# A change to a kernel

A Trainium2 kernel in Tile. Each change is traced through the code before it is run; then its result is given, and at the end why.

## The inputs

From the reference program:

~~~python
kernel_name = 'mk_hybrid_d1_jaxref_r8_3c020f'
~~~

The reference program's inputs, by name, type and shape:

~~~text
L0_attn_a_hidden_states: float32 [4, 512, 128]
L0_attn_a_rms1_w: float32 [128]
L0_attn_a_rms2_w: float32 [128]
L0_attn_a_in_proj_w: float32 [128, 512]
L0_attn_a_conv_w: float32 [256, 1, 4]
L0_attn_a_conv_b: float32 [256]
L0_attn_a_x_proj_w: float32 [256, 96]
L0_attn_a_dt_proj_w: float32 [64, 256]
L0_attn_a_dt_proj_b: float32 [256]
L0_attn_a_A_log: float32 [256, 16]
L0_attn_a_D_skip: float32 [256]
L0_attn_a_out_proj_w: float32 [256, 128]
L0_attn_a_router_w: float32 [128, 8]
L0_attn_a_Wg: float32 [8, 128, 512]
L0_attn_a_Wu: float32 [8, 128, 512]
L0_attn_a_Wd: float32 [8, 512, 128]
L0_attn_b_W_dq: float32 [64, 128]
L0_attn_b_W_uq: float32 [128, 64]
L0_attn_b_W_dkv: float32 [64, 128]
L0_attn_b_W_uk: float32 [128, 64]
L0_attn_b_W_uv: float32 [128, 64]
L0_attn_b_W_o: float32 [128, 128]
L0_ffn_w_gate: int32 [384, 128]
L0_ffn_w_up: int32 [384, 128]
L0_ffn_w_down: int32 [128, 384]
~~~

## The kernel

This version passes the check below.

~~~python
from contextlib import ExitStack
import concourse.bass as bass
import concourse.tile as tile
from concourse import mybir
from concourse.masks import make_identity
from concourse._compat import with_exitstack
F32 = mybir.dt.float32
I32 = mybir.dt.int32
BF16 = mybir.dt.bfloat16
AF = mybir.ActivationFunctionType
ALU = mybir.AluOpType
AX = mybir.AxisListType
PSUM = bass.MemoryType.PSUM
P = 128
B, L, C = 4, 512, 128
NT = L // P
EI, NS, KW, DTR = 256, 16, 4, 64
NE = EI // P
NEXP, FF = 8, 512
NFC = FF // P
HID = 384
NHC = HID // P
NH, HS, KVL = 16, 8, 64
NG = 4
EPS = 1e-5
BIG = 3.0e38
@with_exitstack
def block_kernel(ctx, tc, x, rms1_w, rms2_w, in_proj_w, conv_w, conv_b, x_proj_w,
                 dt_proj_w, dt_proj_b, A_log, D_skip, out_proj_w, router_w, Wg, Wu, Wd,
                 W_dq, W_dqT, W_uqT, W_dkvT, W_uk, W_uv, W_oT, w_gateT, w_upT, w_downT, out):
    nc = tc.nc
    const = ctx.enter_context(tc.tile_pool(name="const", bufs=1))
    keep = ctx.enter_context(tc.tile_pool(name="keep", bufs=B))
    small = ctx.enter_context(tc.tile_pool(name="small", bufs=4))
    experts = ExitStack()
    wpool = experts.enter_context(tc.tile_pool(name="experts", bufs=1))
    xs = []
    for b in range(B):
        xt = keep.tile([P, NT, C], F32, tag="x", name=f"x{b}")
        nc.sync.dma_start(xt, x[b].rearrange("(t p) c -> p t c", p=P))
        xs.append(xt)
    def load(name, shape, src, eng=None, dt=F32, pool=const):
        t = pool.tile(shape, dt, tag=name, name=name)
        (eng or nc.sync).dma_start(t, src)
        return t
    def column(v, n):
        return v.rearrange("(c p o) -> p c o", p=P, o=1)
    r1w = load("r1w", [P, 1, 1], column(rms1_w, 1), nc.scalar)
    w_in = load("w_in", [P, 2 * EI], in_proj_w, nc.scalar)
    cw = load("cw", [P, NE, KW], conv_w.rearrange("(c p) o k -> p c (o k)", p=P), nc.scalar)
    cb = load("cb", [P, NE, 1], column(conv_b, NE), nc.scalar)
    w_xp = load("w_xp", [P, NE, DTR + 2 * NS], x_proj_w.rearrange("(c p) m -> p c m", p=P), nc.scalar)
    w_dt = load("w_dt", [DTR, EI], dt_proj_w, nc.scalar)
    dtb = load("dtb", [P, NE, 1], column(dt_proj_b, NE), nc.scalar)
    A = load("A", [P, NE, NS], A_log.rearrange("(c p) n -> p c n", p=P), nc.scalar)
    Dk = load("Dk", [P, NE, 1], column(D_skip, NE), nc.scalar)
    w_op = load("w_op", [P, NE, C], out_proj_w.rearrange("(c p) m -> p c m", p=P))
    r2w = load("r2w", [P, 1, 1], column(rms2_w, 1))
    w_rt = load("w_rt", [P, NEXP], router_w)
    wg_m = load("wg_m", [P, NEXP, FF], Wg.rearrange("e p f -> p e f"), pool=wpool)
    wu_m = load("wu_m", [P, NEXP, FF], Wu.rearrange("e p f -> p e f"), pool=wpool)
    wd_m = load("wd_m", [P, NEXP, NFC, C], Wd.rearrange("e (c p) m -> p e c m", p=P), pool=wpool)
    ig = load("ig", [P, HID], w_gateT, dt=I32)
    iu = load("iu", [P, HID], w_upT, dt=I32)
    idn = load("idn", [P, NHC, C], w_downT.rearrange("(c p) m -> p c m", p=P), dt=I32)
    w_qk = const.tile([P, 2 * KVL], F32, tag="w_qk", name="w_qk")
    nc.sync.dma_start(w_qk[:, 0:KVL], W_dqT)
    nc.sync.dma_start(w_qk[:, KVL : 2 * KVL], W_dkvT)
    w_dq = load("w_dq", [KVL, C], W_dq)
    w_uq = load("w_uq", [KVL, C], W_uqT)
    w_uk = load("w_uk", [P, KVL], W_uk)
    w_uv = load("w_uv", [P, KVL], W_uv)
    w_o = load("w_o", [P, C], W_oT)
    ident = const.tile([P, P], F32, tag="ident", name="ident")
    make_identity(nc, ident)
    cmask = const.tile([P, P], F32, tag="cmask", name="cmask")
    nc.gpsimd.memset(cmask, 0.0)
    nc.gpsimd.affine_select(
        out=cmask, in_=cmask, pattern=[[-1, P]],
        compare_op=ALU.is_ge, fill=-BIG, base=0, channel_multiplier=1,
    )
    cmaskT = const.tile([P, P], F32, tag="cmaskT", name="cmaskT")
    nc.gpsimd.memset(cmaskT, 0.0)
    nc.gpsimd.affine_select(
        out=cmaskT, in_=cmaskT, pattern=[[1, P]],
        compare_op=ALU.is_ge, fill=-BIG, base=0, channel_multiplier=-1,
    )
    rank_i = const.tile([P, NEXP], I32, tag="rank_i", name="rank_i")
    nc.gpsimd.iota(rank_i, pattern=[[-1, NEXP]], base=NEXP, channel_multiplier=0)
    rank = const.tile([P, NEXP], F32, tag="rank", name="rank")
    nc.vector.tensor_copy(rank, rank_i)
    fwg = const.tile([P, HID], F32, tag="fwg", name="fwg")
    fwu = const.tile([P, HID], F32, tag="fwu", name="fwu")
    fwd = const.tile([P, NHC, C], F32, tag="fwd", name="fwd")
    def rsqrt(v, n):
        r = small.tile([P, n], F32, tag=f"rs{n}", name="rs_r")
        t = small.tile([P, n], F32, tag=f"rt{n}", name="rs_t")
        nc.vector.tensor_scalar(
            t.bitcast(I32), v.bitcast(I32), 1, None, ALU.logical_shift_right
        )
        nc.vector.tensor_scalar(
            r.bitcast(I32), t.bitcast(I32), -1.0, float(0x5F3759DF), ALU.mult, ALU.add
        )
        for _ in range(4):
            nc.vector.tensor_tensor(t, r, r, ALU.mult)
            nc.vector.scalar_tensor_tensor(t, t, -0.5, v, ALU.mult, ALU.mult)
            nc.vector.scalar_tensor_tensor(r, t, 1.5, r, ALU.add, ALU.mult)
        return r
    def moments(src):
        mv = small.tile([P, NT, 2], F32, tag="mv", name="mv")
        st = small.tile([P, NT, 6], F32, tag="st", name="st")
        for t in range(NT):
            nc.vector.bn_stats(st[:, t, :], src[:, t, :])
        for t in range(NT):
            nc.vector.bn_aggr(mv[:, t, :], st[:, t, :])
        return mv
    def layernorm(dst, src):
        mv = moments(src)
        v = small.tile([P, NT], F32, tag="v", name="ln_v")
        nc.vector.tensor_scalar(v, mv[:, :, 1], EPS, None, ALU.add)
        r = rsqrt(v, NT)
        for t in range(NT):
            nc.vector.tensor_scalar(
                dst[:, t, :], src[:, t, :], mv[:, t, 0:1], r[:, t : t + 1], ALU.subtract, ALU.mult
            )
    def rmsnorm(dst, src):
        mv = moments(src)
        v = small.tile([P, NT], F32, tag="v", name="rms_v")
        nc.vector.tensor_tensor(v, mv[:, :, 0], mv[:, :, 0], ALU.mult)
        nc.vector.scalar_tensor_tensor(v, v, EPS, mv[:, :, 1], ALU.add, ALU.add)
        r = rsqrt(v, NT)
        for t in range(NT):
            nc.vector.tensor_scalar(dst[:, t, :], src[:, t, :], r[:, t : t + 1], None, ALU.mult)
    def transposed(ps, dst, src, scale=None):
        pt = ps.tile([P, L], F32, tag="mm", name="pt")
        for t in range(NT):
            nc.tensor.transpose(pt[:, t * P : (t + 1) * P], src[:, t, :], ident)
        if scale is None:
            nc.scalar.copy(dst, pt)
        else:
            nc.scalar.activation(dst, pt, AF.Copy, scale=scale)
    hsT = [keep.tile([P, L], F32, tag="hsT", name=f"hsT{b}") for b in range(B)]
    base = [keep.tile([P, NT, C], F32, tag="base", name=f"base{b}") for b in range(B)]
    gates = [keep.tile([P, NT, NEXP], F32, tag="gates", name=f"gates{b}") for b in range(B)]
    nc.scalar.activation(A, A, AF.Exp)
    nc.vector.tensor_scalar(A, A, -1.0, None, ALU.mult)
    with ExitStack() as first:
        w1 = first.enter_context(tc.tile_pool(name="s1", bufs=1))
        w2 = first.enter_context(tc.tile_pool(name="s2", bufs=2))
        w3 = first.enter_context(tc.tile_pool(name="s3", bufs=3))
        ps_b = first.enter_context(tc.tile_pool(name="ps_b", bufs=2, space=PSUM))
        ps_y = first.enter_context(tc.tile_pool(name="ps_y", bufs=1, space=PSUM))
        ps = first.enter_context(tc.tile_pool(name="ps_m", bufs=2, space=PSUM))
        h0, xi, sz, dbc, delta, du = {}, {}, {}, {}, {}, {}
        def front(b):
            h0[b] = h = w2.tile([P, NT, C], F32, tag="h0", name=f"h0_{b}")
            layernorm(h, xs[b])
            hn = w1.tile([P, NT, C], F32, tag="hn", name="hn")
            rmsnorm(hn, h)
            hT = w1.tile([P, L], F32, tag="hT", name="hT")
            transposed(ps, hT, hn, r1w[:, 0, :])
            xp = w1.tile([P, NE, L + KW - 1], F32, tag="xp", name="xp")
            nc.gpsimd.memset(xp[:, :, 0 : KW - 1], 0.0)
            sz[b] = w2.tile([P, NE, L], F32, tag="sz", name=f"sz_{b}")
            for m in range(2 * NE):
                pm = ps.tile([P, L], F32, tag="mm", name="pm")
                nc.tensor.matmul(pm, w_in[:, m * P : (m + 1) * P], hT, start=True, stop=True)
                nc.scalar.copy(xp[:, m, KW - 1 :] if m < NE else sz[b][:, m - NE, :], pm)
            yield
            xi[b] = w2.tile([P, NE, L], F32, tag="xi", name=f"xi_{b}")
            for e in range(NE):
                xc = xi[b][:, e, :]
                nc.vector.tensor_scalar(xc, xp[:, e, 0:L], cw[:, e, 0:1], None, ALU.mult)
                for k in range(1, KW):
                    nc.vector.scalar_tensor_tensor(
                        xc, xp[:, e, k : k + L], cw[:, e, k : k + 1], xc, ALU.mult, ALU.add
                    )
            yield
            for e in range(NE):
                xc = xi[b][:, e, :]
                nc.scalar.activation(xc, xc, AF.Silu, bias=cb[:, e, :])
            nc.scalar.activation(sz[b], sz[b], AF.Silu)
            pm = ps.tile([P, L], F32, tag="mm", name="pdbc")
            for e in range(NE):
                nc.tensor.matmul(
                    pm[: DTR + 2 * NS, :], w_xp[:, e, :], xi[b][:, e, :],
                    start=(e == 0), stop=(e == NE - 1),
                )
            dbc[b] = w2.tile([DTR + 2 * NS, L], F32, tag="dbc", name=f"dbc_{b}")
            nc.scalar.copy(dbc[b], pm[: DTR + 2 * NS, :])
            yield
            y = w1.tile([P, NE, L], F32, tag="sp_y", name="sp_y")
            r = w1.tile([P, NE, L], F32, tag="sp_r", name="sp_r")
            d = w1.tile([P, NE, L], F32, tag="sp_d", name="sp_d")
            delta[b] = dl = w2.tile([P, NE, L], F32, tag="delta", name=f"delta_{b}")
            for e in range(NE):
                pd = ps.tile([P, L], F32, tag="mm", name="pd")
                nc.tensor.matmul(
                    pd, w_dt[:, e * P : (e + 1) * P], dbc[b][0:DTR, :], start=True, stop=True
                )
                nc.scalar.activation(y[:, e, :], pd, AF.Abs, bias=dtb[:, e, :])
                nc.scalar.activation(r[:, e, :], pd, AF.Relu, bias=dtb[:, e, :])
            nc.scalar.activation(y, y, AF.Exp, scale=-1.0)
            nc.scalar.activation(dl, y, AF.Ln, bias=1.0)
            nc.vector.tensor_scalar(d, y, 1.0, -1.0, ALU.add, ALU.add)
            nc.gpsimd.tensor_tensor(d, y, d, ALU.subtract)
            nc.vector.tensor_tensor(dl, dl, d, ALU.add)
            nc.vector.tensor_tensor(dl, dl, r, ALU.add)
            du[b] = w2.tile([P, NE, L], F32, tag="du", name=f"du_{b}")
            nc.gpsimd.tensor_tensor(du[b], dl, xi[b], ALU.mult)
        def scan(b, ahead):
            yp = ps_y.tile([P, NE, L], F32, tag="yp", name="yp")
            def accumulate(n, hc):
                for e in range(NE):
                    nc.tensor.matmul(
                        yp[:, e, :], ident, hc[:, e, :], start=(n == 0), stop=(n == NS - 1)
                    )
            late = []
            for n in range(NS):
                pb = ps_b.tile([P, L], F32, tag="pb", name="pb")
                pc = ps_b.tile([P, L], F32, tag="pc", name="pc")
                for i, pp in ((n, pb), (NS + n, pc)):
                    nc.tensor.matmul(
                        pp,
                        ident[DTR : DTR + 2 * NS, DTR + i : DTR + i + 1].to_broadcast([2 * NS, P]),
                        dbc[b][DTR : DTR + 2 * NS, :], start=True, stop=True,
                    )
                da = w3.tile([P, NE, L], F32, tag="da", name="da")
                for e in range(NE):
                    nc.scalar.activation(da[:, e, :], delta[b][:, e, :], AF.Exp, scale=A[:, e, n : n + 1])
                cs = w3.tile([P, L], F32, tag="cs", name="cs", bufs=2)
                nc.scalar.copy(cs, pc)
                bx = w3.tile([P, NE, L], F32, tag="bx", name="bx", bufs=2)
                nc.vector.tensor_tensor(
                    bx, du[b], pb.unsqueeze(1).to_broadcast([P, NE, L]), ALU.mult
                )
                hst = w3.tile([P, NE, L], F32, tag="hst", name="hst", bufs=2)
                for e in range(NE):
                    nc.vector.tensor_tensor_scan(
                        hst[:, e, :], da[:, e, :], bx[:, e, :], 0.0, ALU.mult, ALU.add
                    )
                hc = w3.tile([P, NE, L], F32, tag="hc", name="hc")
                nc.gpsimd.tensor_tensor(
                    hc, hst, cs.unsqueeze(1).to_broadcast([P, NE, L]), ALU.mult
                )
                if n % 3 == 1:
                    next(ahead, None)
                late.append((n, hc))
                if len(late) > 1:
                    accumulate(*late.pop(0))
            accumulate(*late.pop(0))
            return yp
        def close(b, yp):
            y = w1.tile([P, NE, L], F32, tag="sp_y", name="y")
            for e in range(NE):
                nc.vector.scalar_tensor_tensor(
                    y[:, e, :], xi[b][:, e, :], Dk[:, e, :], yp[:, e, :], ALU.mult, ALU.add
                )
            nc.gpsimd.tensor_tensor(y, y, sz[b], ALU.mult)
            po = ps.tile([P, NT, C], F32, tag="mm", name="po")
            for t in range(NT):
                for e in range(NE):
                    nc.tensor.matmul(
                        po[:, t, :], y[:, e, t * P : (t + 1) * P], w_op[:, e, :],
                        start=(e == 0), stop=(e == NE - 1),
                    )
            h2 = w2.tile([P, NT, C], F32, tag="h2", name="h2")
            nc.vector.tensor_tensor(h2, h0[b], po, ALU.add)
            nc.gpsimd.tensor_tensor(base[b], xs[b], h2, ALU.add)
            hs = w1.tile([P, NT, C], F32, tag="hs", name="hs")
            rmsnorm(hs, h2)
            transposed(ps, hsT[b], hs, r2w[:, 0, :])
            route(b)
        def route(b):
            pl = ps.tile([P, NT, NEXP], F32, tag="mm", name="pl")
            for t in range(NT):
                nc.tensor.matmul(
                    pl[:, t, :], hsT[b][:, t * P : (t + 1) * P], w_rt, start=True, stop=True
                )
            def tmp(name, n=NEXP):
                return small.tile([P, NT, n], F32, tag=name, name=name)
            def wide(a):
                return a.to_broadcast([P, NT, NEXP])
            lg = tmp("lg")
            nc.vector.tensor_copy(lg, pl)
            best = tmp("best", 1)
            ez = tmp("ez")
            key = tmp("key")
            first = tmp("first", 1)
            sel = tmp("sel")
            hot = tmp("hot")
            ranks = rank.unsqueeze(1).to_broadcast([P, NT, NEXP])
            nc.vector.tensor_reduce(best[:, :, 0], lg, AX.X, ALU.max)
            nc.vector.tensor_tensor(ez, lg, wide(best), ALU.subtract)
            nc.scalar.activation(ez, ez, AF.Exp)
            for k, hit in enumerate((sel, hot)):
                if k:
                    nc.vector.tensor_reduce(best[:, :, 0], lg, AX.X, ALU.max)
                nc.vector.tensor_tensor(key, lg, wide(best), ALU.is_equal)
                nc.vector.tensor_tensor(key, key, ranks, ALU.mult)
                nc.vector.tensor_reduce(first[:, :, 0], key, AX.X, ALU.max)
                nc.vector.tensor_tensor(hit, key, wide(first), ALU.is_equal)
                if not k:
                    nc.vector.scalar_tensor_tensor(lg, hit, -BIG, lg, ALU.mult, ALU.add)
            nc.vector.tensor_tensor(sel, sel, hot, ALU.add)
            tot = tmp("tot", 1)
            nc.vector.tensor_reduce(tot[:, :, 0], ez, AX.X, ALU.add)
            nc.vector.reciprocal(tot, tot)
            nc.vector.tensor_tensor(ez, ez, sel, ALU.mult)
            nc.vector.tensor_tensor(gates[b], ez, wide(tot), ALU.mult)
        for _ in front(0):
            pass
        for b in range(B):
            close(b, scan(b, front(b + 1) if b + 1 < B else iter(())))
    for to, of in ((fwg, ig), (fwu, iu), (fwd, idn)):
        nc.vector.tensor_scalar(to, of, 1.0 / 127.0, None, ALU.mult)
    def ffn(work, ps_g, ps_d, src, dst):
        xn = work.tile([P, NT, C], F32, tag="xn", name="xn")
        layernorm(xn, src)
        xT = work.tile([P, L], F32, tag="xT", name="xT")
        transposed(ps_d, xT, xn)
        yield
        hT = work.tile([P, NHC, L], F32, tag="fh", name="fh")
        for f in range(NHC):
            glu(work, ps_g, hT[:, f, :], fwg[:, f * P : (f + 1) * P], fwu[:, f * P : (f + 1) * P], xT)
        yield
        pd = ps_d.tile([P, L], F32, tag="mm", name="fpd")
        for f in range(NHC):
            nc.tensor.matmul(pd, fwd[:, f, :], hT[:, f, :], start=(f == 0), stop=(f == NHC - 1))
        yT = work.tile([P, L], F32, tag="yT", name="yT")
        nc.scalar.copy(yT, pd)
        yield
        pt = ps_d.tile([P, NT, C], F32, tag="mm", name="fpt")
        for t in range(NT):
            nc.tensor.transpose(pt[:, t, :], yT[:, t * P : (t + 1) * P], ident)
        nc.vector.tensor_tensor(dst, src, pt, ALU.add)
    def glu(work, ps_g, dst, wg, wu, xT):
        pg = ps_g.tile([P, L], F32, tag="pg", name="pg")
        pu = ps_g.tile([P, L], F32, tag="pu", name="pu")
        nc.tensor.matmul(pg, wg, xT, start=True, stop=True)
        nc.tensor.matmul(pu, wu, xT, start=True, stop=True)
        sg = work.tile([P, L], F32, tag="sg", name="sg", bufs=3)
        nc.scalar.activation(sg, pg, AF.Silu)
        nc.vector.tensor_tensor(dst, sg, pu, ALU.mult)
    with ExitStack() as third:
        w2 = third.enter_context(tc.tile_pool(name="m2", bufs=2))
        ps_g = third.enter_context(tc.tile_pool(name="ps_g", bufs=2, space=PSUM))
        ps_d = third.enter_context(tc.tile_pool(name="ps_d", bufs=2, space=PSUM))
        def down(b, e, hT):
            pd = ps_d.tile([P, NT, C], F32, tag="mm", name="mpd")
            for t in range(NT):
                for f in range(NFC):
                    nc.tensor.matmul(
                        pd[:, t, :], hT[:, f, t * P : (t + 1) * P], wd_m[:, e, f, :],
                        start=(f == 0), stop=(f == NFC - 1),
                    )
            ye = w2.tile([P, NT, C], F32, tag="ye", name="ye")
            nc.vector.tensor_tensor(
                ye, gates[b][:, :, e : e + 1].to_broadcast([P, NT, C]), pd, ALU.mult
            )
            nc.gpsimd.tensor_tensor(base[b], base[b], ye, ALU.add)
        late = []
        feed = None
        for b in range(B):
            for e in range(NEXP):
                hT = w2.tile([P, NFC, L], F32, tag="mh", name="mh")
                for f in range(NFC):
                    cols = slice(f * P, (f + 1) * P)
                    glu(w2, ps_g, hT[:, f, :], wg_m[:, e, cols], wu_m[:, e, cols], hsT[b])
                late.append((b, e, hT))
                if len(late) > 1:
                    down(*late.pop(0))
                if b and e in (1, 2, 3, 4):
                    if e == 1:
                        feed = ffn(w2, ps_g, ps_d, base[b - 1], xs[b - 1])
                    next(feed, None)
        down(*late.pop(0))
        for _ in ffn(w2, ps_g, ps_d, base[B - 1], xs[B - 1]):
            pass
    experts.close()
    with ExitStack() as fourth:
        w1 = fourth.enter_context(tc.tile_pool(name="a1", bufs=1))
        w2 = fourth.enter_context(tc.tile_pool(name="a2", bufs=2))
        dram = fourth.enter_context(tc.tile_pool(name="a_dram", bufs=2, space=bass.MemoryType.DRAM))
        ps = fourth.enter_context(tc.tile_pool(name="ps_a", bufs=1, space=PSUM))
        ps_s = fourth.enter_context(tc.tile_pool(name="ps_s", bufs=2, space=PSUM))
        ps_t = fourth.enter_context(tc.tile_pool(name="ps_t", bufs=2, space=PSUM))
        ps_o = fourth.enter_context(tc.tile_pool(name="ps_o", bufs=1, space=PSUM))
        identb = w1.tile([P, P], BF16, tag="identb", name="identb")
        nc.vector.tensor_copy(identb, ident)
        maskq = w1.tile([P, P], BF16, tag="maskq", name="maskq")
        nc.vector.tensor_copy(maskq, cmask)
        maskk = w1.tile([P, P], BF16, tag="maskk", name="maskk")
        nc.vector.tensor_copy(maskk, cmaskT)
        w_up = w1.tile([P, C], F32, tag="w_up", name="w_up")
        nc.vector.tensor_copy(w_up[0:KVL, :], w_uq)
        pk = ps.tile([P, L], F32, tag="mm", name="pk")
        nc.tensor.matmul(pk[:, 0:C], w_uq, w_dq, start=True, stop=True)
        m1 = w1.tile([P, C], F32, tag="m1", name="m1")
        nc.vector.tensor_copy(m1, pk[:, 0:C])
        pk = ps.tile([P, L], F32, tag="mm", name="pk")
        nc.tensor.matmul(pk[KVL:P, 0:C], w_uk, m1, start=True, stop=True)
        nc.vector.tensor_copy(w_up[KVL:P, :], pk[KVL:P, 0:C])
        pk = ps.tile([P, L], F32, tag="mm", name="pk")
        nc.tensor.matmul(pk[KVL:P, 0:C], w_uv, w_o, start=True, stop=True)
        veff = w1.tile([P, C], F32, tag="veff", name="veff")
        nc.vector.tensor_copy(veff[KVL:P, :], pk[KVL:P, 0:C])
        qs, ks, vs = [], [], []
        for i in range(2):
            qs.append(w1.tile([96, NH, L], BF16, tag=f"qs{i}", name=f"qs{i}"))
            k = w1.tile([96, NH, L], BF16, tag=f"ks{i}", name=f"ks{i}")
            nc.gpsimd.memset(k[64:96, :, :], -1.0)
            ks.append(k)
            va = w1.tile([P, NT, NH, 32], F32, tag=f"va{i}", name=f"va{i}")
            nc.gpsimd.memset(va, 0.0)
            nc.gpsimd.memset(va[:, :, :, HS : HS + 1], 1.0)
            vs.append(va)
        def three(parts, x, rest, early, late):
            early(parts[0], x)
            nc.vector.tensor_tensor(rest, x, parts[0], ALU.subtract)
            nc.vector.tensor_copy(parts[1], rest)
            late.tensor_tensor(parts[2], rest, parts[1], ALU.subtract)
        def project(b):
            xn = w2.tile([P, NT, C], F32, tag="axn", name="axn")
            layernorm(xn, xs[b])
            xT = w2.tile([P, L], F32, tag="axT", name="axT")
            transposed(ps, xT, xn)
            pq = ps.tile([P, L], F32, tag="mm", name="pq")
            nc.tensor.matmul(pq, w_qk, xT, start=True, stop=True)
            qk = w2.tile([P, L], F32, tag="qk", name="qk")
            nc.scalar.copy(qk, pq)
            for stack, rows in ((qs[b % 2], slice(0, KVL)), (ks[b % 2], slice(KVL, P))):
                pq = ps.tile([P, L], F32, tag="mm", name="pu")
                nc.tensor.matmul(pq, w_up[rows, :], qk[rows, :], start=True, stop=True)
                parts = w2.tile([P, 3, L], BF16, tag="parts", name="parts")
                rest = w2.tile([P, L], F32, tag="rest", name="rest")
                three([parts[:, i, :] for i in range(3)], pq, rest, nc.scalar.copy, nc.gpsimd)
                out_d = dram.tile([3, NH, HS, L], BF16, tag="parts_d", name="parts_d")
                nc.sync.dma_start(out_d.rearrange("i h d l -> (h d) i l"), parts)
                for i in range(3):
                    for j in range(3):
                        at = (3 * i + j) * HS
                        nc.sync.dma_start(
                            stack[at : at + HS, :, :],
                            out_d[j if rows.start == 0 else i].rearrange("h d l -> d h l"),
                        )
            va = vs[b % 2]
            pv = ps.tile([P, NT, C], F32, tag="mm", name="pv")
            for t in range(NT):
                nc.tensor.matmul(
                    pv[:, t, :], qk[KVL:P, t * P : (t + 1) * P], veff[KVL:P, :], start=True, stop=True
                )
            for t in range(NT):
                nc.vector.tensor_copy(
                    va[:, t, :, 0:HS], pv[:, t, :].rearrange("p (h d) -> p h d", d=HS)
                )
        NP9 = 9 * HS
        def maxima(b):
            q, k = qs[b % 2], ks[b % 2]
            mx = w2.tile([P, NT, NH], F32, tag="mx", name="mx")
            for t in range(NT):
                w = (t + 1) * P
                n = L // w
                for h0 in range(0, NH, n):
                    sc = ps_s.tile([P, L], F32, tag="sc", name="sc")
                    for h in range(h0, h0 + n):
                        c = (h - h0) * w
                        nc.tensor.matmul(
                            sc[:, c : c + w], q[0:NP9, h, t * P : w], k[0:NP9, h, 0:w],
                            start=True, stop=False,
                        )
                        nc.tensor.matmul(
                            sc[:, c + t * P : c + w], identb, maskq, start=False, stop=True
                        )
                    nc.vector.tensor_reduce(
                        mx[:, t, h0 : h0 + n],
                        sc[:, 0 : n * w].rearrange("p (h k) -> p h k", k=w), AX.X, ALU.max,
                    )
            parts = w2.tile([P, NT, 3, NH], BF16, tag="mparts", name="mparts")
            rest = w2.tile([P, NT, NH], F32, tag="mrest", name="mrest")
            three(
                [parts[:, :, i, :] for i in range(3)], mx, rest, nc.vector.tensor_copy, nc.vector
            )
            pm = ps.tile([3 * NH, L], BF16, tag="mm", name="pmx")
            for t in range(NT):
                nc.tensor.transpose(
                    pm[:, t * P : (t + 1) * P], parts[:, t].rearrange("p i h -> p (i h)"), identb
                )
            mT = w2.tile([3 * NH, L], BF16, tag="mT", name="mT")
            nc.vector.tensor_copy(mT, pm)
            m_d = dram.tile([3, NH, L], BF16, tag="m_d", name="m_d")
            nc.sync.dma_start(m_d.rearrange("i h l -> (i h) l"), mT)
            nc.sync.dma_start(q[NP9 : NP9 + 3, :, :], m_d)
        scale = float(HS) ** -0.5
        def attend(b):
            q, k, va = qs[b % 2], ks[b % 2], vs[b % 2]
            yn = w2.tile([P, NT, NH, HS], F32, tag="yn", name="yn")
            def exps(g):
                got = [{} for _ in range(4)]
                h0 = 4 * g
                for banks in (
                    [[(0, 0, 0)], [(1, 0, 0)]],
                    [[(0, 1, 0), (0, 3, L - P)], [(1, 1, 0), (1, 3, L - P)]],
                    [[(2, 0, 0)], [(3, 0, 0)]],
                    [[(2, 1, 0), (2, 3, L - P)], [(3, 1, 0), (3, 3, L - P)]],
                    [[(0, 2, 0), (1, 2, 2 * P)], [(2, 2, 0), (3, 2, 2 * P)]],
                ):
                    pt = ps_t.tile([P, 2, L], F32, tag="st", name="st")
                    p = w2.tile([P, 2, L], F32, tag="p", name="p", bufs=10)
                    for i, blocks in enumerate(banks):
                        for j, kt, c in blocks:
                            rows = slice(kt * P, (kt + 1) * P)
                            nc.tensor.matmul(
                                pt[:, i, c : c + L - kt * P], k[0 : NP9 + 3, h0 + j, rows],
                                q[0 : NP9 + 3, h0 + j, kt * P : L], start=True, stop=False,
                            )
                            nc.tensor.matmul(
                                pt[:, i, c : c + P], identb, maskk, start=False, stop=True
                            )
                            got[j][kt] = p[:, i, c : c + L - kt * P]
                    nc.scalar.activation(p, pt, AF.Exp, scale=scale)
                return got
            def weigh(g, got):
                po = ps_o.tile([P, L], F32, tag="po", name="po")
                for kt in range(NT):
                    for j in range(4):
                        nc.tensor.matmul(
                            po[32 * j : 32 * j + 32, kt * P : L], va[:, kt, 4 * g + j, :],
                            got[j][kt], start=(kt == 0), stop=(kt == NT - 1),
                        )
                yT = w2.tile([P, L], F32, tag="ayT", name="ayT")
                nc.scalar.copy(yT, po)
                return yT
            def divide(g, yT):
                pt = ps.tile([P, NT, 4, 32], F32, tag="mm", name="pyt")
                for t in range(NT):
                    nc.tensor.transpose(
                        pt[:, t].rearrange("p h r -> p (h r)"), yT[:, t * P : (t + 1) * P], ident
                    )
                rec = w2.tile([P, NT, 4, 1], F32, tag="rec", name="rec")
                nc.vector.reciprocal(rec, pt[:, :, :, HS : HS + 1])
                nc.vector.tensor_tensor(
                    yn[:, :, 4 * g : 4 * g + 4, :],
                    rec.to_broadcast([P, NT, 4, HS]), pt[:, :, :, 0:HS], ALU.mult,
                )
            tiles = {}
            sums = {}
            for g in range(NG + 2):
                if g < NG:
                    tiles[g] = exps(g)
                if 1 <= g <= NG:
                    sums[g - 1] = weigh(g - 1, tiles.pop(g - 1))
                if g >= 2:
                    divide(g - 2, sums.pop(g - 2))
            nc.gpsimd.tensor_tensor(
                base[b], xs[b], yn.rearrange("p t h d -> p t (h d)"), ALU.add
            )
        project(0)
        maxima(0)
        for b in range(B):
            if b + 1 < B:
                project(b + 1)
                maxima(b + 1)
            attend(b)
    with ExitStack() as fifth:
        w2 = fifth.enter_context(tc.tile_pool(name="f2", bufs=2))
        ps_g = fifth.enter_context(tc.tile_pool(name="ps_g2", bufs=2, space=PSUM))
        ps_d = fifth.enter_context(tc.tile_pool(name="ps_d2", bufs=2, space=PSUM))
        steps = []
        for b in range(B):
            o = w2.tile([P, NT, C], F32, tag="o", name="o")
            f = ffn(w2, ps_g, ps_d, base[b], o)
            next(f)
            next(f)
            steps.append((b, f, o))
            while len(steps) > (1 if b + 1 < B else 0):
                i, g, res = steps.pop(0)
                for _ in g:
                    pass
                nc.sync.dma_start(out[i].rearrange("(t p) c -> p t c", p=P), res)
_A = "L0_attn_a_"
_B = "L0_attn_b_"
_F = "L0_ffn_"
_INS = [
    ("x", _A + "hidden_states", False),
    ("rms1_w", _A + "rms1_w", False),
    ("rms2_w", _A + "rms2_w", False),
    ("in_proj_w", _A + "in_proj_w", False),
    ("conv_w", _A + "conv_w", False),
    ("conv_b", _A + "conv_b", False),
    ("x_proj_w", _A + "x_proj_w", False),
    ("dt_proj_w", _A + "dt_proj_w", False),
    ("dt_proj_b", _A + "dt_proj_b", False),
    ("A_log", _A + "A_log", False),
    ("D_skip", _A + "D_skip", False),
    ("out_proj_w", _A + "out_proj_w", False),
    ("router_w", _A + "router_w", False),
    ("Wg", _A + "Wg", False),
    ("Wu", _A + "Wu", False),
    ("Wd", _A + "Wd", False),
    ("W_dq", _B + "W_dq", False),
    ("W_dqT", _B + "W_dq", True),
    ("W_uqT", _B + "W_uq", True),
    ("W_dkvT", _B + "W_dkv", True),
    ("W_uk", _B + "W_uk", False),
    ("W_uv", _B + "W_uv", False),
    ("W_oT", _B + "W_o", True),
    ("w_gateT", _F + "w_gate", True),
    ("w_upT", _F + "w_up", True),
    ("w_downT", _F + "w_down", True),
]
def kernel(**inputs):
    import numpy as _np
    import concourse.bacc as _bacc
    import concourse.tile as _tile
    from concourse import mybir as _mybir
    from concourse.bass_utils import run_bass_kernel_spmd as _run
    nc = _bacc.Bacc("TRN2", target_bir_lowering=False, num_devices=1)
    arrays, args = {}, []
    for name, of, flip in _INS:
        a = _np.asarray(inputs[of])
        a = _np.ascontiguousarray(a.T if flip else a)
        arrays[f"in_{name}_dram"] = a
        args.append(nc.dram_tensor(f"in_{name}_dram", a.shape, _mybir.dt.from_np(a.dtype), kind="ExternalInput").ap())
    args.append(nc.dram_tensor("out_0_dram", (B, L, C), F32, kind="ExternalOutput").ap())
    with _tile.TileContext(nc) as tc:
        block_kernel(tc, *args)
    r = _run(nc, [arrays], core_ids=[0])
    return r.results[0]["out_0_dram"]
~~~

## The check

Each version is built for the chip and then run in the instruction-level simulator with its race detector on. The run must end, and the outputs must be finite and agree with the reference within bounds. A version can fail by a data race, a semaphore race, a deadlock, NaN or inf, wrong values, a read of memory that it has not written, or a refusal by the build. The simulator fills memory that was never written with NaN and refuses most reads of bytes that still belong to an earlier tile. Tile gives a tile its slot at its first write; tiles of one tag take their slots in the order in which the code first writes them, while other ready work may be reordered; a deadlock over slots is found when the kernel is built. The race detector takes semaphore waits and drains, with what follows from them, as order. Queue order serves between TensorE's matmuls and transposes, except in the row-tile case below; on another engine it does not order a compute instruction's write after an earlier compute instruction's read, whatever the distance. It also counts as data races, when nothing orders them, two engines on one PSUM bank and 32-partition quadrant, reads included; two matmuls from different row tiles of one tiling mode into one bank and quadrant; and two Pool instructions in which different Q7 cores both read or both write the same 16 partitions, the cores being counted from each operand's start partition. A wait on an engine's compute instruction covers its earlier compute instructions. Most reads of SBUF or PSUM bytes last written under another tensor's name are refused, padding included.

## Change 1, to the kernel above

~~~diff
--- before.py
+++ after.py
@@ -89,6 +89,14 @@
     nc.gpsimd.iota(rank_i, pattern=[[-1, NEXP]], base=NEXP, channel_multiplier=0)
     rank = const.tile([P, NEXP], F32, tag="rank", name="rank")
     nc.vector.tensor_copy(rank, rank_i)
+    below = const.tile([3, L], BF16, tag="below", name="below")
+    nc.gpsimd.memset(below, -1.0)
+    identb = const.tile([P, P], BF16, tag="identb", name="identb")
+    nc.vector.tensor_copy(identb, ident)
+    maskq = const.tile([P, P], BF16, tag="maskq", name="maskq")
+    nc.vector.tensor_copy(maskq, cmask)
+    maskk = const.tile([P, P], BF16, tag="maskk", name="maskk")
+    nc.vector.tensor_copy(maskk, cmaskT)
     fwg = const.tile([P, HID], F32, tag="fwg", name="fwg")
     fwu = const.tile([P, HID], F32, tag="fwu", name="fwu")
     fwd = const.tile([P, NHC, C], F32, tag="fwd", name="fwd")
@@ -386,35 +394,35 @@
         ps_s = fourth.enter_context(tc.tile_pool(name="ps_s", bufs=2, space=PSUM))
         ps_t = fourth.enter_context(tc.tile_pool(name="ps_t", bufs=2, space=PSUM))
         ps_o = fourth.enter_context(tc.tile_pool(name="ps_o", bufs=1, space=PSUM))
-        identb = w1.tile([P, P], BF16, tag="identb", name="identb")
-        nc.vector.tensor_copy(identb, ident)
-        maskq = w1.tile([P, P], BF16, tag="maskq", name="maskq")
-        nc.vector.tensor_copy(maskq, cmask)
-        maskk = w1.tile([P, P], BF16, tag="maskk", name="maskk")
-        nc.vector.tensor_copy(maskk, cmaskT)
         w_up = w1.tile([P, C], F32, tag="w_up", name="w_up")
-        nc.vector.tensor_copy(w_up[0:KVL, :], w_uq)
+        by_head = w_up.rearrange("p (d h) -> p h d", h=NH)
+        nc.vector.tensor_copy(by_head[0:KVL], w_uq.rearrange("p (h d) -> p h d", d=HS))
         pk = ps.tile([P, L], F32, tag="mm", name="pk")
         nc.tensor.matmul(pk[:, 0:C], w_uq, w_dq, start=True, stop=True)
         m1 = w1.tile([P, C], F32, tag="m1", name="m1")
         nc.vector.tensor_copy(m1, pk[:, 0:C])
         pk = ps.tile([P, L], F32, tag="mm", name="pk")
         nc.tensor.matmul(pk[KVL:P, 0:C], w_uk, m1, start=True, stop=True)
-        nc.vector.tensor_copy(w_up[KVL:P, :], pk[KVL:P, 0:C])
+        nc.vector.tensor_copy(
+            by_head[KVL:P], pk[KVL:P, 0:C].rearrange("p (h d) -> p h d", d=HS)
+        )
         pk = ps.tile([P, L], F32, tag="mm", name="pk")
         nc.tensor.matmul(pk[KVL:P, 0:C], w_uv, w_o, start=True, stop=True)
         veff = w1.tile([P, C], F32, tag="veff", name="veff")
         nc.vector.tensor_copy(veff[KVL:P, :], pk[KVL:P, 0:C])
         qs, ks, vs = [], [], []
         for i in range(2):
+            va = w1.tile([P, NT, NH, 32], F32, tag=f"va{i}", name=f"va{i}")
+            nc.any.memset(va, 0.0)
+            nc.any.memset(va[:, :, :, HS : HS + 1], 1.0)
+            vs.append(va)
             qs.append(w1.tile([96, NH, L], BF16, tag=f"qs{i}", name=f"qs{i}"))
             k = w1.tile([96, NH, L], BF16, tag=f"ks{i}", name=f"ks{i}")
-            nc.gpsimd.memset(k[64:96, :, :], -1.0)
+            nc.sync.dma_start(
+                k[9 * HS : 9 * HS + 3, :, :], below.unsqueeze(1).to_broadcast([3, NH, L])
+            )
             ks.append(k)
-            va = w1.tile([P, NT, NH, 32], F32, tag=f"va{i}", name=f"va{i}")
-            nc.gpsimd.memset(va, 0.0)
-            nc.gpsimd.memset(va[:, :, :, HS : HS + 1], 1.0)
-            vs.append(va)
+        NP9 = 9 * HS
         def three(parts, x, rest, early, late):
             early(parts[0], x)
             nc.vector.tensor_tensor(rest, x, parts[0], ALU.subtract)
@@ -435,14 +443,24 @@
                 parts = w2.tile([P, 3, L], BF16, tag="parts", name="parts")
                 rest = w2.tile([P, L], F32, tag="rest", name="rest")
                 three([parts[:, i, :] for i in range(3)], pq, rest, nc.scalar.copy, nc.gpsimd)
-                out_d = dram.tile([3, NH, HS, L], BF16, tag="parts_d", name="parts_d")
-                nc.sync.dma_start(out_d.rearrange("i h d l -> (h d) i l"), parts)
-                for i in range(3):
+                if rows.start == 0:
+                    parts_d = dram.tile([3, HS, NH, L], BF16, tag="q_d", name="q_d")
+                    nc.sync.dma_start(parts_d.rearrange("j d h l -> (d h) j l"), parts)
+                    for i in range(3):
+                        nc.sync.dma_start(
+                            stack[3 * HS * i : 3 * HS * (i + 1)].rearrange("r h l -> r (h l)"),
+                            parts_d.rearrange("j d h l -> (j d) (h l)"),
+                        )
+                else:
+                    parts_d = dram.tile([3, 3, HS, NH, L], BF16, tag="k_d", name="k_d")
                     for j in range(3):
-                        at = (3 * i + j) * HS
                         nc.sync.dma_start(
-                            stack[at : at + HS, :, :],
-                            out_d[j if rows.start == 0 else i].rearrange("h d l -> d h l"),
+                            parts_d[:, j].rearrange("i d h l -> (d h) i l"), parts
+                        )
+                    for i in range(3):
+                        nc.sync.dma_start(
+                            stack[3 * HS * i : 3 * HS * (i + 1)].rearrange("r h l -> r (h l)"),
+                            parts_d[i].rearrange("j d h l -> (j d) (h l)"),
                         )
             va = vs[b % 2]
             pv = ps.tile([P, NT, C], F32, tag="mm", name="pv")
@@ -454,7 +472,6 @@
                 nc.vector.tensor_copy(
                     va[:, t, :, 0:HS], pv[:, t, :].rearrange("p (h d) -> p h d", d=HS)
                 )
-        NP9 = 9 * HS
         def maxima(b):
             q, k = qs[b % 2], ks[b % 2]
             mx = w2.tile([P, NT, NH], F32, tag="mx", name="mx")
@@ -467,11 +484,13 @@
                         c = (h - h0) * w
                         nc.tensor.matmul(
                             sc[:, c : c + w], q[0:NP9, h, t * P : w], k[0:NP9, h, 0:w],
-                            start=True, stop=False,
+                            start=True, stop=False, skip_group_check=True,
                         )
-                        nc.tensor.matmul(
-                            sc[:, c + t * P : c + w], identb, maskq, start=False, stop=True
-                        )
+                    nc.tensor.matmul(
+                        sc[:, 0 : n * w].rearrange("p (h k) -> p h k", k=w)[:, :, t * P : w],
+                        identb, maskq.unsqueeze(1).to_broadcast([P, n, P]),
+                        start=False, stop=True, skip_group_check=True,
+                    )
                     nc.vector.tensor_reduce(
                         mx[:, t, h0 : h0 + n],
                         sc[:, 0 : n * w].rearrange("p (h k) -> p h k", k=w), AX.X, ALU.max,
@@ -512,12 +531,18 @@
                             rows = slice(kt * P, (kt + 1) * P)
                             nc.tensor.matmul(
                                 pt[:, i, c : c + L - kt * P], k[0 : NP9 + 3, h0 + j, rows],
-                                q[0 : NP9 + 3, h0 + j, kt * P : L], start=True, stop=False,
-                            )
-                            nc.tensor.matmul(
-                                pt[:, i, c : c + P], identb, maskk, start=False, stop=True
+                                q[0 : NP9 + 3, h0 + j, kt * P : L],
+                                start=True, stop=False, skip_group_check=True,
                             )
                             got[j][kt] = p[:, i, c : c + L - kt * P]
+                        n, step = len(blocks), blocks[-1][2] // P or 1
+                        nc.tensor.matmul(
+                            pt[:, i].rearrange("p (a c) -> p a c", c=P)[
+                                :, 0 : step * (n - 1) + 1 : step, :
+                            ],
+                            identb, maskk.unsqueeze(1).to_broadcast([P, n, P]),
+                            start=False, stop=True, skip_group_check=True,
+                        )
                     nc.scalar.activation(p, pt, AF.Exp, scale=scale)
                 return got
             def weigh(g, got):
~~~

### Trace

1. The hunks, in order.
- Hunk 1: adds `below` [3, 512] bf16 to `const`, set to -1.0; moves `identb`, `maskq`, `maskk` from pool `a1` to `const`.
- Hunk 2: `w_up` is written through `by_head`, so column d·16+h receives source column h·8+d; the `va` memsets go to `nc.any`; the memset of `k[64:96]` becomes a DMA from `below` into `k[72:75]`; `NP9` moves up.
- Hunk 3: DRAM staging gets tags `q_d` [3, 8, 16, 512] and `k_d` [3, 3, 8, 16, 512]; each stack is filled by three DMAs of 24 partitions.
- Hunk 4: removes the old `NP9` line.
- Hunk 5: in `maxima`, the mask matmul leaves the head loop and becomes one matmul over `n` blocks of `sc` (pool `ps_s`).
- Hunk 6: in `exps`, the mask matmul leaves the block loop and becomes one matmul per bank `pt[:, i]` (pool `ps_t`).

2. Hunk 1, space and writers. The additions are 1024 + 3 × 256 = 1792 bytes per partition, now held for the whole kernel. The peak with the expert weights and the `s1`, `s2`, `s3` pools is not summed here; growth is small. `ident`, `cmask` and `cmaskT` are written above the new copies, under the names read. `below` starts at partition 0 and lies within one Q7 core's 16 partitions, so the new Pool memset has ordinary core ownership.

3. Hunk 2, `w_up`. `by_head = w_up.rearrange("p (d h) -> p h d", h=NH)` keeps the partition in dim 0. Element (h, d) lands at column d·16+h: (0,0) → 0, (3,2) → 35, (15,7) → 127. All 128 columns of both row halves are written once. The matmul `pq = w_up[rows, :].T @ qk[rows, :]` then has partition d·16+h, which matches `(d h)` in both staging DMAs. `veff` keeps `(h d)`, and `va` and `yn` still read it so.

4. Hunk 2, rows of `k`. Are rows read that the removed memset used to write? The reads are `k[0:NP9]` and `k[0 : NP9 + 3]`, rows 0 to 74. Rows 0 to 71 come from `project`, rows 72 to 74 from the new DMA, and rows 75 to 95 are never read. The DMA source has a zero step on a middle dim; the destination names each element once, and no cast occurs. The memset carried no order that anything else needed, since rows 64 to 71 were overwritten anyway. The two `va` memsets overlap on column 8 and Tile tracks them as writes of one tile.

5. Hunk 3, pairing. Old: row (3i+j)·8+d held part j for q and part i for k. New q: block i takes `(j d)`, so row 24i+8j+d holds part j. New k: `parts_d[:, j]` receives part i at index [i, j], and block i takes `parts_d[i]`, so row 24i+8j+d holds part i. Row 37 (i=1, j=1, d=5) and row 71 (i=2, j=2, d=7) agree with the old layout. All three `j` slices of `k_d` are written before the first read, so the nine products are unchanged.

6. Hunk 5, geometry. `sc` is [128, 512] fp32, 2048 bytes, one bank, all four quadrants written. The trips:
- t=0: w=128, n=4, c = 0, 128, 256, 384.
- t=1: w=256, n=2, c = 0, 256.
- t=2: w=384, n=1, c = 0.
- t=3: w=512, n=1, c = 0.
The mask view selects columns c+t·128 to c+w of each head, the same columns as before, at most 512 in total.

7. Hunk 5, written-bits. Does the single `start=False` matmul add to every head's scores? The Trainium skill, "PSUM — Partial Sum Buffer", states that a first matmul clears the bits over the whole 2 KiB bank on the quadrants it writes, leaves the data, and that a matmul without that flag adds where the bit is set and overwrites where it is clear. It warns that two groups open in one bank and quadrant cannot both use the flag, and that no error is raised. Matmuls land in issue order. For t=0, h0=0, with `start=True` on each score matmul:
- h=0 clears the bank, sets columns 0–127.
- h=1 clears the bank, sets 128–255.
- h=2 clears, sets 256–383.
- h=3 clears, sets 384–511.
The mask matmul then finds bits set on 384–511 only. It adds there and overwrites 0–383 with `maskq`, that is 0 or -BIG. In the passing code each mask matmul directly followed its own head's start. For t=1 head h0 loses columns 128–255 and keeps 0–127; t=2 and t=3 are right. The scores of those diagonal blocks are lost.

8. Consequence for `mx`. At t=0, heads with h mod 4 ≠ 3 get max = 0 in every row, since the diagonal entry of `maskq` is 0. At t=1, even heads get max(0, scores over keys 0–127). The max is only a shift, applied through rows 72–74 to every key of a query, and cancels in `divide`. It does harm only if exp overflows or a whole row underflows: with scale 8^-0.5 ≈ 0.354, that needs a raw score more than about 250 above the shift, or all scores far below it. `setup_inputs` is not printed, so the size of the scores is not known.

9. Hunk 6, geometry. `pt` is [128, 2, 512] fp32; `pt[:, i]` is one bank.
- `[(0,0,0)]`: n=1, step = 0 or 1 = 1, slice 0:1, columns 0–127.
- `[(0,1,0),(0,3,384)]`: n=2, step=3, slice 0:4:3, columns 0–127 and 384–511.
- `[(0,2,0),(1,2,256)]`: n=2, step=2, slice 0:3:2, columns 0–127 and 256–383.
These match the old c to c+128, and every column of each bank is written before the `Exp`.

10. Hunk 6, written-bits. In `[(0,1,0),(0,3,384)]`, block kt=1 starts and sets 0–383; block kt=3 starts, clears the bank and sets 384–511. The mask matmul adds on 384–511 and overwrites 0–127 with `maskk`. Columns 128–383 keep correct data. So the kt=1 diagonal block of every head becomes exp(0) = 1 on allowed entries and 0 on masked ones. In the last bank pair the kt=2 diagonal block of heads j=0 and j=2 is replaced likewise. These weights do not share the shift of the other blocks, so nothing cancels: queries 128–255 of all heads and 256–383 of half the heads get uniform weights on their own tile, in every batch.

11. Finiteness. 1.0 × (-BIG) in bf16 is finite, added to a score it stays finite, and its exp is 0. The overwritten rows contain a diagonal 1, so their sums are at least 1 and `reciprocal` is finite. A non-finite value can come only from step 8: overflow at queries 0–127, or a zero sum there. The three-way bf16 split of q and k hints at large scores but does not fix their size.

12. Builder. `skip_group_check=True` appears on every matmul of these groups; the Trainium skill does not say what it checks, and the name points to a group check being switched off. A broadcast moving operand of at most 512 columns with a strided output in one bank breaks no stated rule.

13. Weighing. No race, deadlock or unwritten read was found. The loss of scores in step 10 is certain on every schedule and reaches `base[b]` and the output. NaN or inf from the wrong maxima is possible and would be met first, but it depends on scores beyond roughly 250. A refusal of the new access patterns or of space is less likely. The forecast is finite, wrong values.

Verdict before the run: it gives wrong values (chance of passing: 4 in 100).

### Result

The version produced NaN or inf.

~~~text
NonfiniteError: dt.float32@st_4718_set:[[1024, 128], [1, 1024]]_acted has 8036 nonfinite elements, 6.1309814453125%
~~~

## Trying a fix

Steps 7, 8 and 10 found this fault: repeated starts make the mask matmul overwrite scores. The message's 8036 nonfinite elements are 6.13% of `st_4718_set`, [128, 1024]; likely a kt=0 `Exp` overflowed under step 8's wrong maxima. A repair can start each bank once, in `maxima` and in `exps`.

~~~diff
--- before.py
+++ after.py
@@ -485,5 +485,5 @@
                         nc.tensor.matmul(
                             sc[:, c : c + w], q[0:NP9, h, t * P : w], k[0:NP9, h, 0:w],
-                            start=True, stop=False, skip_group_check=True,
+                            start=(h == h0), stop=False, skip_group_check=True,
                         )
                     nc.tensor.matmul(
@@ -533,5 +533,5 @@
                                 pt[:, i, c : c + L - kt * P], k[0 : NP9 + 3, h0 + j, rows],
                                 q[0 : NP9 + 3, h0 + j, kt * P : L],
-                                start=True, stop=False, skip_group_check=True,
+                                start=(c == 0), stop=False, skip_group_check=True,
                             )
                             got[j][kt] = p[:, i, c : c + L - kt * P]
~~~

The first score matmul clears each bank; later ones find clear bits on their disjoint columns and overwrite stale data. The combined mask then finds every selected column's bit set and adds. Every `blocks` list begins with c = 0 and has no second zero. No space or DMA is added. A layout or race fault hidden by the early stop remains possible, but the traced layouts match, so passing is likely. Chance of passing: 93 in 100.

The patched version passed the check.

The run confirms that one start per bank, in `maxima` and in `exps`, restores finite and correct values; the patched version was not run on a chip. The patch cures the fault and gives up nothing of the change: the combined mask matmuls stay. The two hunks were tested only together, so neither is proven alone. The printed code shows no other place with this slip.

## Why change 1 failed

The rule comes from the Trainium skill, "PSUM — Partial Sum Buffer": a first matmul clears the written-bits of its whole bank on the quadrants it writes, and a later matmul without the flag overwrites where a bit is clear. Before the change each mask matmul directly followed its own head's or block's start. By the skill page a chip loses the same scores with no error (not run).

The trace in hindsight. Steps 7 and 8 found the cause; step 13 misranked its effect: "NaN or inf from the wrong maxima is possible and would be met first, but it depends on scores beyond roughly 250." The size of the scores is not printed, yet the forecast treated small scores as the likelier case. Step 11 noted the hint and dropped it: "hints at large scores but does not fix their size". The printed code pointed further: `three` splits q, k and `mx` itself into three bf16 parts, and the 72 stacked rows of q and k give nine products, precision that is likely needed only when scores are large enough for bf16 rounding to move the exponent. No step counted the exposure: at t=0, 12 of 16 heads, with 8256 unmasked entries each, in 4 batches lose their shift, and one overflow suffices. The bank and column counts of steps 6, 7, 9 and 10 hold.

To carry over. When several `start=True` matmuls share a PSUM bank and 32-partition quadrant and an accumulating matmul onto an earlier one's columns comes after a later start, trace the written-bits block by block. If the lost values feed a softmax maximum, count how many exponentials lose their shift before ranking overflow below finite wrong values.
